# A change to a kernel

A Trainium2 kernel in raw Bass. Each change is traced through the code before it is run; then its result is given, and at the end why.

## The inputs

From the reference program:

~~~python
kernel_name = 'mk_hybrid_d1_jaxref_r4_fb9d23'
~~~

The reference program's inputs, by name, type and shape:

~~~text
L0_attn_a_u: float32 [2, 2048, 256]
L0_attn_a_A_diag: float32 [256]
L0_attn_a_Bmat: float32 [256, 256]
L0_attn_a_Cmat: float32 [256, 256]
L0_attn_a_Dmat: float32 [256, 256]
L0_attn_a_h0: float32 [256]
L0_attn_a_ln_gamma: float32 [256]
L0_attn_a_ln_beta: float32 [256]
L0_attn_b_w_kv_down: float32 [256, 128]
L0_attn_b_w_kv_up: float32 [128, 2048]
L0_attn_b_w_q: float32 [256, 1024]
L0_attn_b_w_out: float32 [1024, 256]
L0_ffn_W_r: float32 [256, 256]
L0_ffn_W_k: float32 [256, 256]
L0_ffn_W_v: float32 [256, 256]
L0_ffn_mu_r: float32 [256]
L0_ffn_mu_k: float32 [256]
~~~

## The kernel

This version passes the check below. Parts that the changes do not touch are left out, as marked.

~~~python
from contextlib import ExitStack
import concourse.bass as bass
from concourse import mybir
ALU = mybir.AluOpType
ACT = mybir.ActivationFunctionType
AX = mybir.AxisListType
F32 = mybir.dt.float32
F32R = mybir.dt.float32r
BF16 = mybir.dt.bfloat16
P = 128
NB, T, C = 2, 2048, 256
CH = C // P
BLK = 512
NBLK = T // BLK
TPB = BLK // P
NT = T // P
NBL = NB * NBLK
NH, DH = 16, 64
NPAIR = NH // 2
RANK = 128
# ... lines 21 to 27 stand in the diff
LEAD = 20
MIX = [(1, 0), (1, 1), (0, 0), (0, 1)]
UNITS = [(b, p, j) for b in range(NB) for p in range(NPAIR) for j in range(NBLK)]
NU = len(UNITS)
STATS_BEFORE = {(0, 1, 0): 1, (1, 2, 0): 0}
class Waits:
    def __init__(self, engine):
        self.engine, self.seen = engine, {}
    def wait_ge(self, sem, value):
        if value > self.seen.get(sem.name, 0):
            self.seen[sem.name] = value
            self.engine.wait_ge(sem, value)
def terms(a, b):
    return [(a[0], b[0]), (a[0], b[1]), (a[1], b[0])]
class Plan:
    def __init__(self):
        self.tasks, self.bank = [], {}
# ... lines 45 to 52 stand in the diff
            for t in range(TPB * (UNITS[idx][2] + 1)):
                self.step_of[idx, t] = len(self.step_of)
        self.freed = [None] * 8
# ... lines 56 to 65 left out
        self.bank[task] = entries
# ... lines 67 to 75 left out
    def add(self, *task):
        kind = task[0]
        self.tasks.append(task)
        self.normal[task] = self.n_normal
        self.kinds[kind] = self.kinds.get(kind, 0) + 1
        self.nth[task] = self.kinds[kind]
        if kind in ("ssm_normal", "turn_normal"):
            self.n_normal += TPB
        elif kind in ("ssm_front", "turn"):
            self.take(task, *self.any_bank(CH))
        elif kind in ("tail_norm", "att_normal"):
            self.n_normal += 2
        elif kind in ("ssm_states", "ssm_output", "update"):
# ... lines 89 to 91 left out
        elif kind in ("x_stats", "g_stats"):
# ... lines 93 to 97 left out
        elif kind in ("query", "key", "value", "turn_max", "latent", "denominators", "turn_tiles", "project"):
            self.take(task, self.one_bank())
        elif kind == "maximum":
            self.take(task, (5, 6))
# ... lines 102 to 107 stand in the diff
            if t:
                self.n_acc += 2 if t == 1 and x0 else 1
            self.acc[idx, t] = self.n_acc
# ... lines 111 to 119 left out
        for task in tasks:
# ... lines 121 to 126 left out
    def mixer_stats(self, b, version, parts):
        return [[(*t, version) for t in piece] for piece in self.seq_stats(b, parts)]
# ... lines 129 to 206 left out
    def need(self, *task):
        if task in self.done:
            return
        self.done.add(task)
        kind = task[0]
        if kind == "turn_tiles":
            _, b, t = task
            if b:
                self.need("query", self.unit_of(b - 1, NPAIR - 1, t // TPB))
            self.need("att_normal", b, t)
        elif kind == "latent":
            _, b, j = task
            if b:
                self.need("key", self.unit_of(b - 1, NPAIR - 1, j))
                self.need("value", self.unit_of(b - 1, NPAIR - 1, j))
            for t in range(j * TPB, (j + 1) * TPB, 2):
                self.need("turn_tiles", b, t)
        elif kind in ("query", "key", "value"):
# ... lines 225 to 230 stand in the diff
            _, idx, c, t = task
# ... lines 232 to 238 stand in the diff
            idx = task[1]
            assert ("minus_max", idx) in self.done
        elif kind == "score":
            self.need("turn_max", task[1])
        elif kind == "take_out" and task[1] >= 2:
            assert ("two_parts", task[1] - 2) in self.done
        elif kind == "two_parts" and task[1]:
            assert ("project", task[1] - 1, 1) in self.done
        elif kind == "weigh":
            _, idx, t = task
            self.need("value", idx - UNITS[idx][2] + t // TPB)
# ... lines 250 to 255 stand in the diff
    def fillers(self):
        out, start = [], self.start
        for idx, (b, p, j) in enumerate(UNITS):
            n, first, at = b * NPAIR + p, idx - j, start[idx]
            early = 8 if p == NPAIR - 1 and b + 1 < NB else 0
            if p == 0:
# ... lines 262 to 269 stand in the diff
        return sorted(out, key=lambda x: x[:2])
    def attention(self):
        self.freed = [None] * 8
        self.add("attention_start")
        self.need("turn_tiles", 0, 0)
        self.add("latent_weights")
        for kind in ("key", "query", "value"):
            self.need(kind, 0)
        steps = list(self.step_of)
# ... lines 279 to 284 stand in the diff
            self.need("maximum", idx, c, t)
            at += 1
            if (c, t) == (UNITS[idx][2], TPB - 1):
                self.need("minus_max", idx)
# ... lines 289 to 296 stand in the diff
                fillers.remove(open_[0])
                self.need(*open_[0][2])
        def output():
            nonlocal divisor
# ... lines 301 to 304 left out
            if divisor is not None and not pieces:
                self.need("scale_out", divisor)
                parts.append(divisor)
                divisor = None
# ... lines 309 to 315 stand in the diff
            maximum()
            if n == 0:
                self.need("turn_tiles", 0, TPB)
            if n == 1:
                self.need("latent", 0, 1)
        self.need("key", 1)
        self.need("query", 1)
# ... lines 323 to 330 stand in the diff
                maximum()
            for step in steps[s:s + 2]:
                self.need("score", *step)
            if at < goal:
# ... lines 335 to 340 left out
            for idx, t in steps[max(0, s - 2):s]:
                self.need("weigh", idx, t)
                self.need("accumulate", idx, t)
                if t == TPB * (UNITS[idx][2] + 1) - 1:
                    self.need("take_out", idx)
# ... lines 346 to 351 stand in the diff
                self.add_all(side.pop(0))
# ... lines 353 to 359 stand in the diff
            fillers = [x for x in fillers if x[2] not in self.done]
        assert at == len(maxima) and not side
def build(nc, u, wA, wF, wKD, wPair, aDiag, h0, gb, mu, out):
    plan = Plan()
    tasks, step_of = plan.tasks, plan.step_of
    with ExitStack() as ctx:
        def sb(where, name, shape, dt=F32):
            return where.enter_context(nc.sbuf_tensor(name, shape, dt))
        def sem(name):
            return ctx.enter_context(nc.semaphore(name))
        scores = ctx.enter_context(nc.psum_tensor("scores", [P, 4, BLK], F32))
        heads_out = ctx.enter_context(nc.psum_tensor("heads_out", [P, BLK], F32))
        two_heads = ctx.enter_context(nc.psum_tensor("two_heads", [P, 2, BLK], F32))
# ... lines 373 to 376 left out
        def bank(task, i=0):
            return banks[plan.bank[task][i][0][0]]
        def free(task, i=0):
            return [(emptied[b], n) for b, n in plan.bank[task][i][1]]
        def full(task, i=0):
            b, n = plan.bank[task][i][2]
            return filled[b], n
        def empty(task, i=0):
            b, n = plan.bank[task][i][2]
            return emptied[b], n
# ... lines 387 to 394 stand in the diff
            sem(s) for s in ("minus_mean_ok", "zeros_ok", "soft_v", "soft_a", "decay_ok"))
        act_gamma, act_beta, not_nan, no_nan, nan_to_num, x_plus_ssm = (
            sem(s) for s in ("act_gamma", "act_beta", "not_nan", "no_nan", "nan_to_num", "x_plus_ssm"))
# ... lines 398 to 410 stand in the diff
        rstd = sb(ctx, "rstd", [P, NB * NT])
        minus_mean = sb(ctx, "minus_mean", [P, NB * NT])
        def channel_weights(where, w):
            return {"w": sb(where, f"wF{w}", [P, 3, CH, C]), "mu": sb(where, f"mu{w}", [P, 2, CH]),
# ... lines 415 to 420 left out
        M = {}
# ... lines 422 to 441 left out
        with ExitStack() as ph:
# ... lines 443 to 448 left out
            wP_raw = sb(ph, "wP_raw", [P, WPC])
            wP_hi = [sb(ph, f"wP_hi{i}", [P, WPC], F32R) for i in range(2)]
            wP_lo = [sb(ph, f"wP_lo{i}", [P, WPC], F32R) for i in range(2)]
# ... lines 452 to 456 left out
            V = [sb(ph, f"V{i}", [P, TPB, P]) for i in range(NVS)]
            prob = [sb(ph, f"prob{i}", [P, 2, BLK]) for i in range(NPROB)]
            kd_raw = prob[NPROB - 1][:, 0, 0:CH * RANK].rearrange("p (c r) -> p c r", c=CH)
            axn = [sb(ph, f"att_xn{i}", [P, C]) for i in range(4)]
# ... lines 461 to 471 stand in the diff
            oT = [sb(ph, f"oT{i}", [P, BLK]) for i in range(2)]
            oT_hi = sb(ph, "oT_hi", [P, BLK], F32R)
            oT_lo = sb(ph, "oT_lo", [P, BLK], F32R)
# ... lines 475 to 482 left out
        def head(h):
            return slice(h * DH, (h + 1) * DH)
# ... lines 485 to 488 left out
        def seq_roots(b, version):
            return plan.roots["inverse_std", "seq", b, b * NT, (b + 1) * NT, version]
# ... lines 491 to 498 left out
        def tensor_program(pe):
            w = Waits(pe)
            def product(dst, pairs, first=True, last=True):
                for n, (l, r) in enumerate(pairs):
                    made = pe.matmul(dst, l, r, start=first and n == 0, stop=last and n == len(pairs) - 1)
                return made
            def transposed(task, normal, xn_of):
                for h in range(CH):
                    for s, v in free(task, h):
# ... lines 508 to 514 stand in the diff
                kind = task[0]
                if kind == "ssm_front":
                    i = task[1]
# ... lines 518 to 527 left out
                elif kind == "ssm_output":
                    i = task[1]
                    s_, x = i % 2, i % 3
# ... lines 531 to 580 left out
                elif kind == "turn_tiles":
# ... lines 582 to 585 left out
                    for h in range(CH):
                        for q in range(2):
                            made = pe.transpose(bank(task)[:, (2 * h + q) * P:(2 * h + q + 1) * P], axn[(t + q) % 4][:, h * P:(h + 1) * P], ident[:, :])
                    made.then_inc(full(task)[0], 1)
                elif kind == "latent":
                    _, b, j = task
                    cols = slice(j * BLK, (j + 1) * BLK)
                    for s, v in free(task):
                        w.wait_ge(s, v)
                    for t in range(j * TPB, (j + 1) * TPB, 2):
                        w.wait_ge(*empty(("turn_tiles", b, t)))
                    w.wait_ge(kd_ok, 1)
# ... lines 598 to 600 left out
                    product(bank(task), pairs).then_inc(full(task)[0], 1)
                elif kind == "query":
                    b, n, j = unit(task[1])
# ... lines 604 to 610 stand in the diff
                    for c in range(CH):
                        pairs += terms(wp(n, c * P, (c + 1) * P), (axT_hi[:, c, cols], axT_lo[:, c, cols]))
                    product(bank(task), pairs).then_inc(full(task)[0], 1)
                elif kind == "key":
                    b, n, j = unit(task[1])
# ... lines 616 to 629 stand in the diff
                        made = product(bank(task)[:, t * P:(t + 1) * P], terms((lat_hi[:, tc], lat_lo[:, tc]), wp(n, 3 * P, 4 * P)))
                    made.then_inc(full(task)[0], 1)
                elif kind == "maximum":
                    _, idx, c, t = task
                    j, q, k = UNITS[idx][2], q_hi[idx % NQ], k_hi[(idx - UNITS[idx][2] + c) % NKS]
                    width = (t + 1) * P if c == j else BLK
                    for s, v in free(task):
# ... lines 637 to 650 stand in the diff
                    for s, v in free(task):
                        w.wait_ge(s, v)
                    w.wait_ge(row_max_ok, idx + 1)
                    for t in range(TPB):
                        made = pe.transpose(bank(task)[:, t * P:(t + 1) * P], row_max[:, t, :, :].rearrange("p a b -> p (a b)"), ident[:, :])
                    made.then_inc(full(task)[0], 1)
                elif kind == "score":
                    _, idx, t = task
                    j = UNITS[idx][2]
                    c, tt = divmod(t, TPB)
                    x0, kc, i, g = tt * P if c == j else 0, slice(tt * P, (tt + 1) * P), idx % NQ, (idx - j + c) % NKS
                    for h in range(2):
                        for s, v in free(task, h):
                            w.wait_ge(s, v)
# ... lines 665 to 677 stand in the diff
                        pe.matmul(bank(task, h)[:, x0:], k_hi[g][head(h), kc], q_lo[i][head(h), x0:], start=False, stop=False)
                    for h in range(2):
                        pe.matmul(bank(task, h)[:, x0:], sel[head(h), :], neg_max[i][head(h), x0:], start=False, stop=True).then_inc(full(task, h)[0], 1)
                elif kind == "weigh":
                    _, idx, t = task
                    j = UNITS[idx][2]
                    c, tt = divmod(t, TPB)
                    x0, step = tt * P if c == j else 0, step_of[idx, t]
# ... lines 686 to 691 stand in the diff
                        made = pe.matmul(heads_out[head(h), x0:], V[(idx - j + c) % NVS][:, tt, head(h)], prob[step % NPROB][:, h, x0:],
                                         start=t == 0, stop=t == TPB * (j + 1) - 1)
                    made.then_inc(weighed, 1)
                elif kind == "denominators":
# ... lines 696 to 698 left out
                    w.wait_ge(acc_ok, plan.acc[last_step(idx)])
                    for h in range(2):
                        made = pe.matmul(bank(task)[head(h), :], ones[:, :], acc[idx % 2][:, h, :], start=True, stop=True)
                    made.then_inc(full(task)[0], 1)
                elif kind == "project":
                    _, idx, half = task
                    n = unit(idx)[1]
# ... lines 706 to 711 stand in the diff
                    made.then_inc(full(task)[0], 1)
        def vector_program(ve):
            w = Waits(ve)
            def split(hi, lo, raw, hi_sem, lo_sem, n):
# ... lines 716 to 723 stand in the diff
                w.wait_ge(minus_mean_ok, n_roots)
                if task[-1] == 3:
                    w.wait_ge(normalised, plan.normal[task])
                ve.bn_stats(stats[:, n % 4, :], src).then_inc(bn_stats, 1)
                w.wait_ge(bn_stats, n + 1)
                ve.bn_aggr(mean_var[:, k, :], stats[:, n % 4, :]).then_inc(bn_aggr, 1)
            n_stats = n_roots = 0
            for task in tasks:
                kind = task[0]
                if kind == "x_stats":
                    _, of, b, k, version = task
# ... lines 735 to 816 left out
                elif kind == "mix_tokens":
                    _, f, i = task
                    s_, xT, mix, done = i % 2, M[f]["xT"], M[f]["mix"], ffn[f]
                    for n, (r, h) in enumerate(MIX):
                        w.wait_ge(done["mix_old"], 4 * i + n + 1)
                        ve.scalar_tensor_tensor(out=mix[:, s_, r, h, :], in0=xT[:, s_, h, 1:BLK + 1], scalar=wgt[f]["mu"][:, r, h:h + 1],
                                                in1=mix[:, s_, r, h, :], op0=ALU.mult, op1=ALU.add).then_inc(done["mix"], 1)
                elif kind == "update":
                    _, f, i = task
                    s_, m_, done = i % 2, M[f], ffn[f]
                    for t0 in range(0, TPB, 2):
                        w.wait_ge(*full(task, t0 // 2))
                        w.wait_ge(*empty(("products", f, i), CH + t0 // 2))
                        w.wait_ge(done["x_plus_ffn"], 2 * (i - 1))
                        ve.tensor_tensor(m_["upd"][:, s_, t0:t0 + 2, :], bank(task, t0 // 2).rearrange("p (t c) -> p t c", c=C),
# ... lines 832 to 861 stand in the diff
                    w.wait_ge(att_xT_hi_ok, (b * NT + t) // 2 + 1)
                    ve.tensor_tensor(axT_lo[:, :, cols], bank(task).rearrange("p (h x) -> p h x", h=CH), axT_hi[:, :, cols], ALU.subtract).then_inc(empty(task)[0], 1)
                elif kind == "latent":
                    _, b, j = task
                    cols = slice(j * BLK, (j + 1) * BLK)
                    w.wait_ge(lat_hi_ok, b * NBLK + j + 1)
                    ve.tensor_tensor(lat_lo[:, cols], bank(task), lat_hi[:, cols], ALU.subtract).then_inc(empty(task)[0], 1)
                elif kind == "query":
                    idx = task[1]
                    w.wait_ge(q_hi_ok, plan.nth[task])
                    ve.scalar_tensor_tensor(out=q_lo[idx % NQ][:, :], in0=bank(task), scalar=DH ** -0.5, in1=q_hi[idx % NQ][:, :],
                                            op0=ALU.mult, op1=ALU.subtract).then_inc(empty(task)[0], 1)
                elif kind == "key":
                    idx = task[1]
                    w.wait_ge(k_hi_ok, plan.nth[task])
                    ve.tensor_tensor(k_lo[idx % NKS][:, :], bank(task), k_hi[idx % NKS][:, :], ALU.subtract).then_inc(empty(task)[0], 1)
                elif kind == "maximum":
                    _, idx, c, t = task
# ... lines 880 to 886 stand in the diff
                    w.wait_ge(*empty(("maximum", idx, j, TPB - 1)))
# ... lines 888 to 898 stand in the diff
                    _, idx, half = task
                    b, p, j = UNITS[idx]
                    k = b * NT + j * TPB + 2 * half
                    w.wait_ge(*full(task))
                    if p:
                        w.wait_ge(*empty(("project", idx - NBLK, half)))
                    ve.tensor_tensor(X[:, k:k + 2, :], X[:, k:k + 2, :], bank(task).rearrange("p (t c) -> p t c", c=C), ALU.add).then_inc(empty(task)[0], 1)
        def scalar_program(ac):
            w = Waits(ac)
            def normalise(dst, src, k):
                return ac.activation(dst, src, ACT.Identity, bias=minus_mean[:, k:k + 1], scale=rstd[:, k:k + 1])
            for task in tasks:
# ... lines 911 to 973 left out
                elif kind == "products":
                    _, f, i = task
# ... lines 976 to 985 left out
                elif kind == "square":
                    _, f, i = task
                    if i >= 2:
                        w.wait_ge(*full(("update", f, i - 2), 1))
                    for m in range(CH):
                        w.wait_ge(*empty(("products", f, i), m))
# ... lines 992 to 997 stand in the diff
                    w.wait_ge(*full(task))
                    if b:
                        w.wait_ge(*full(("query", plan.unit_of(b - 1, NPAIR - 1, t // TPB))))
                    ac.activation(axT_hi[:, :, cols], bank(task).rearrange("p (h x) -> p h x", h=CH), ACT.Copy).then_inc(att_xT_hi_ok, 1)
                elif kind == "latent":
                    _, b, j = task
                    w.wait_ge(*full(task))
                    if b:
                        w.wait_ge(*full(("key", plan.unit_of(b - 1, NPAIR - 1, j))))
# ... lines 1007 to 1026 left out
                elif kind == "turn_max":
                    idx = task[1]
                    w.wait_ge(*full(task))
                    if idx >= NQ:
                        w.wait_ge(*full(("score", *last_step(idx - NQ)), 1))
                    ac.activation(neg_max[idx % NQ][:, :], bank(task), ACT.Copy, scale=-1.0).then_inc(empty(task)[0], 1)
                elif kind == "score":
                    _, idx, t = task
                    step = step_of[idx, t]
                    x0 = P * max(0, t - TPB * UNITS[idx][2])
                    if step >= NPROB:
                        old, was = list(step_of)[step - NPROB]
                        w.wait_ge(weighed, step - NPROB + 1)
                        w.wait_ge(acc_ok, plan.acc[old, max(was, 1)])
                    for h in range(2):
                        w.wait_ge(*full(task, h))
                        ac.activation(prob[step % NPROB][:, h, x0:], bank(task, h)[:, x0:], ACT.Exp).then_inc(empty(task, h)[0], 1)
                elif kind == "take_out":
                    idx = task[1]
                    w.wait_ge(weighed, step_of[last_step(idx)] + 1)
                    if idx >= 2:
                        w.wait_ge(oT_lo_ok, idx - 1)
                    ac.activation(oT[idx % 2][:, :], heads_out[:, :], ACT.Copy).then_inc(oT_raw_ok, 1)
                elif kind == "denominators":
# ... lines 1051 to 1053 left out
                    ac.activation(rden[:, :], bank(task), ACT.Copy).then_inc(empty(task)[0], 1)
                elif kind == "two_parts":
                    idx = task[1]
                    w.wait_ge(oT_ok, idx + 1)
                    if idx:
                        w.wait_ge(*full(("project", idx - 1, 1)))
# ... lines 1060 to 1071 stand in the diff
                    k = task[1]
                    m = k // 2
                    two = nrm[:, m % 2, :, :]
                    w.wait_ge(normalised, plan.normal[task] + 2)
                    w.wait_ge(small_in, 48)
                    po.tensor_tensor(two, two, gamma_beta[:, 0:1, :].broadcast_to([P, 2, C]), ALU.mult).then_inc(act_gamma, 1)
                    w.wait_ge(act_gamma, m + 1)
                    po.tensor_tensor(two, two, gamma_beta[:, 1:2, :].broadcast_to([P, 2, C]), ALU.add).then_inc(act_beta, 1)
                elif kind == "tail_add":
# ... lines 1081 to 1083 left out
                    po.tensor_tensor(X[:, k:k + 2, :], X[:, k:k + 2, :], clp[:, m % 2, :, :], ALU.add).then_inc(x_plus_ssm, 1)
                elif kind == "channel_start":
                    w.wait_ge(*empty(att_end))
                elif kind == "update":
                    _, f, i = task
                    for t0 in range(0, TPB, 2):
                        k = i * TPB + t0
                        w.wait_ge(*empty(task, t0 // 2))
# ... lines 1092 to 1111 stand in the diff
                        continue
                    step = step_of[idx, t]
                    x0 = P * max(0, t - TPB * UNITS[idx][2])
# ... lines 1115 to 1120 stand in the diff
                        old = prob[(step - 1) % NPROB]
                        po.tensor_tensor(total[:, :, x0:], old[:, :, x0:], new[:, :, x0:], ALU.add).then_inc(acc_ok, 1)
                        if x0:
                            po.tensor_copy(total[:, :, 0:x0], old[:, :, 0:x0]).then_inc(acc_ok, 1)
                    else:
                        w.wait_ge(acc_ok, plan.acc[idx, t - 1])
                        po.tensor_tensor(total[:, :, x0:], total[:, :, x0:], new[:, :, x0:], ALU.add).then_inc(acc_ok, 1)
# ... lines 1128 to 1134 stand in the diff
                    w.wait_ge(oT_hi_ok, idx + 1)
                    po.tensor_tensor(oT_lo[:, :], oT[idx % 2][:, :], oT_hi[:, :], ALU.subtract).then_inc(oT_lo_ok, 1)
        def sync_program(sp):
            w = Waits(sp)
            def load_x(i):
                sp.dma_start(X[:, i * TPB:(i + 1) * TPB, :],
                             u[i * BLK:(i + 1) * BLK, :].rearrange("(t p) c -> p t c", p=P)).then_inc(x_in[i], 16)
# ... lines 1142 to 1151 left out
            for task in tasks:
                kind = task[0]
                if kind == "attention_start":
                    w.wait_ge(ffn["a"]["x_plus_ffn"], 2 * NBL)
                    sp.dma_start(kd_raw[:, :, :], wKD).then_inc(kd_in, 16)
# ... lines 1157 to 1163 stand in the diff
                    sp.dma_start(wgt["b"]["mu"][:, :, :], mu).then_inc(mu_in, 16)
                    sp.dma_start(wgt["b"]["w"][:, :, :, :], wF).then_inc(wF_in, 16)
                elif kind == "update" and task[1] == "b":
                    i = task[2]
                    w.wait_ge(ffn["b"]["x_plus_ffn"], 2 * i + 2)
                    sp.dma_start(out[i * BLK:(i + 1) * BLK, :].rearrange("(t p) c -> p t c", p=P),
                                 X[:, i * TPB:(i + 1) * TPB, :]).then_inc(stored, 16)
# ... lines 1171 to 1208 left out
~~~

## The check

Each version is built for the chip and then run in the instruction-level simulator with its race detector on. The run must end, and the outputs must be finite and agree with the reference within bounds. A version can fail by a data race, a semaphore race, a deadlock, NaN or inf, wrong values, a read of memory that it has not written, or a refusal by the build. The simulator fills memory that was never written with NaN and refuses most reads of bytes that still belong to an earlier tile.

## Change 1, to the kernel above

~~~diff
--- before.py
+++ after.py
@@ -21,7 +21,8 @@
 EPS = 1e-5
 CLAMP = 1e6
 MASKED = -3.0e38
-WPC = 2 * P + P + P + C
+WQKV = 2 * P + P + P
+WPC = WQKV + C
 NPROB = 4
 NQ = 4
 NKS, NVS = 7, 6
@@ -45,8 +46,8 @@
         self.normal, self.stats, self.roots, self.acc = {}, {}, {}, {}
         self.n_normal = self.n_stats = self.n_roots = self.n_acc = self.step = self.turn = 0
         self.count = [0] * 8
-        self.in_steps, self.done = False, set()
-        self.kinds, self.nth = {}, {}
+        self.in_steps, self.done, self.chores = False, set(), []
+        self.kinds, self.nth, self.masked = {}, {}, {}
         self.start, self.step_of = [], {}
         for idx in range(NU):
             self.start.append(len(self.step_of))
@@ -102,6 +103,8 @@
         elif kind == "score":
             n = 2 * (self.step_of[task[1:]] % 2)
             self.take(task, (n,), (n + 1,))
+        elif kind == "mask":
+            self.masked[task[1:]] = self.nth[task]
         elif kind == "accumulate":
             _, idx, t = task
             x0 = P * max(0, t - TPB * UNITS[idx][2])
@@ -225,6 +228,8 @@
             b, p, j = UNITS[task[1]]
             self.need("latent", b, j)
             self.need("load_pair", b * NPAIR + p)
+            while chores := [x for x in self.chores if x[0] == "pair_lo"]:
+                self.chore(chores[0])
             if kind == "query" and task[1] >= NQ:
                 assert ("score", task[1] - NQ, TPB * (UNITS[task[1] - NQ][2] + 1) - 1) in self.done
         elif kind == "maximum":
@@ -232,7 +237,11 @@
             self.need("query", idx)
             self.need("key", idx - UNITS[idx][2] + c)
         elif kind == "load_pair" and task[1] >= 2:
+            assert all((k, (task[1] - 1) * NBLK - 1) in self.done for k in ("query", "key", "value"))
+        elif kind == "load_out" and task[1] >= 2:
             assert ("project", (task[1] - 1) * NBLK - 1, 1) in self.done
+        elif kind == "project":
+            assert ("load_out", UNITS[task[1]][0] * NPAIR + UNITS[task[1]][1]) in self.done
         elif kind == "minus_max" and task[1]:
             self.need("turn_max", task[1] - 1)
         elif kind == "turn_max":
@@ -250,6 +259,11 @@
         self.add(*task)
         if kind == "turn_tiles" and task[2] + 2 < NT:
             self.need("att_normal", task[1], task[2] + 2)
+        if kind == "load_pair":
+            self.chores += [("pair_lo", task[1], i) for i in range(2)]
+    def chore(self, task):
+        self.chores.remove(task)
+        self.need(*task)
     @staticmethod
     def unit_of(b, p, j):
         return (b * NPAIR + p) * NBLK + j
@@ -262,8 +276,6 @@
                 for t in range(j * TPB, (j + 1) * TPB, 2):
                     out.append((at - LEAD - 18, at - LEAD - 7, ("turn_tiles", b, t)))
                 out.append((at - LEAD - 16, at - LEAD - 6, ("latent", b, j)))
-            if j == 0:
-                out.append((at - LEAD - 9, at - LEAD - 9, ("load_pair", n)))
             out.append((max(start[idx - 3] if idx >= NQ else -99, at - LEAD - 8), at - LEAD - 2, ("query", idx)))
             out.append((max(start[first] + 4 if j == 3 else start[first] - LEAD - 8, at + TPB * j - LEAD - 10 - early), at + TPB * j - LEAD - 4, ("key", idx)))
             out.append((max(start[first] + 4 if j >= 2 else start[first] - LEAD - 8, at + TPB * j - 14 - early), at + TPB * j - 3 - early, ("value", idx)))
@@ -279,6 +291,8 @@
         maxima = [(idx, c, t) for idx, (_, _, j) in enumerate(UNITS) for c in range(j + 1) for t in range(TPB)]
         fillers, side, at, s = self.fillers(), [], 0, -2
         ended, divisor, pieces, parts = [], None, [], []
+        loads = [(start_of - LEAD - 14, ("load_pair", n)) for n, start_of in enumerate(self.start[::NBLK])]
+        loads += [(start_of - 10, ("load_out", n)) for n, start_of in enumerate(self.start[::NBLK])]
         def maximum():
             nonlocal at
             idx, c, t = maxima[at]
@@ -289,8 +303,12 @@
                 fillers.append((s + 2, self.start[idx] - 4, ("turn_max", idx)))
             invert()
         def invert():
-            if pieces:
-                self.need("invert", divisor, pieces.pop(0))
+            if self.chores:
+                self.chore(self.chores[0])
+            else:
+                for _ in range(2 if UNITS[divisor or 0][2] in (0, 3) else 1):
+                    if pieces:
+                        self.need("invert", divisor, pieces.pop(0))
         def filler(latest):
             open_ = sorted((x for x in fillers if x[0] <= s and x[2] not in self.done), key=lambda x: x[1])
             if open_ and open_[0][1] <= latest:
@@ -309,7 +327,7 @@
             if divisor is None and ended and ended[0][0] <= s:
                 divisor = ended.pop(0)[1]
                 self.need("denominators", divisor)
-                pieces.extend(range(TPB))
+                pieces.extend(range(2 * TPB))
                 return True
             return False
         for n in range(TPB):
@@ -323,8 +341,11 @@
         self.need("turn_max", 0)
         self.in_steps = True
         for s in range(0, len(steps) + 2, 2):
+            for load in sorted(x for x in loads if x[0] <= s):
+                loads.remove(load)
+                self.need(*load[1])
             for b in [STATS_BEFORE[UNITS[i]] for i in range(NU) if s == self.start[i] and UNITS[i] in STATS_BEFORE]:
-                side += self.mixer_stats(b, 2 if b else 3, NBLK)
+                side += self.mixer_stats(b, 2 if b else 3, NT)
             urgent = max([self.start[i] + TPB * (UNITS[i][2] + 1) for i in range(NU) if self.start[i] <= s + 4])
             goal = min(len(maxima), max(urgent, min(s + 2 + LEAD, at + 3)))
             if at < goal:
@@ -346,6 +367,9 @@
                     ended.append((s + 2, idx))
             if at < goal:
                 maximum()
+            for idx, t in steps[s:s + 2]:
+                if t >= TPB * UNITS[idx][2]:
+                    self.need("mask", idx, t)
             if not output():
                 filler(s + 8)
             if side:
@@ -353,7 +377,7 @@
         self.in_steps = False
         while fillers or ended or parts or divisor is not None:
             s += 2
-            for _ in range(TPB):
+            for _ in range(2 * TPB):
                 invert()
             output()
             filler(10 ** 6)
@@ -387,8 +411,8 @@
         x_in = [sem(f"x_in{i}") for i in range(NBL)]
         small_in, wA_in, mu_in, wF_in, kd_in, wP_in, stored = (
             sem(s) for s in ("small_in", "wA_in", "mu_in", "wF_in", "kd_in", "wP_in", "stored"))
-        ident_zero, ident_ok, att_fill, att_const, mask_rows = (
-            sem(s) for s in ("ident_zero", "ident_ok", "att_fill", "att_const", "mask_rows"))
+        ident_zero, ident_ok, att_fill, att_const, masked = (
+            sem(s) for s in ("ident_zero", "ident_ok", "att_fill", "att_const", "masked"))
         bn_stats, bn_aggr, normalised, var_eps, root, rstd_ok = (
             sem(s) for s in ("bn_stats", "bn_aggr", "normalised", "var_eps", "root", "rstd_ok"))
         minus_mean_ok, zeros_ok, soft_v, soft_a, decay_ok = (
@@ -398,13 +422,13 @@
         mu_ok = sem("mu_ok")
         ffn = {w: {s: sem(f"{s}_{w}") for s in ("edge", "mix_old", "mix", "relu", "kact", "x_plus_ffn")}
                for w in "ab"}
-        kd_hi_ok, kd_ok, wP_hi_ok, wP_ok = (sem(s) for s in ("kd_hi_ok", "kd_ok", "wP_hi_ok", "wP_ok"))
+        kd_hi_ok, kd_ok, wP_hi_ok, wP_ok, wO_hi_ok, wO_ok = (
+            sem(s) for s in ("kd_hi_ok", "kd_ok", "wP_hi_ok", "wP_ok", "wO_hi_ok", "wO_ok"))
         att_xT_hi_ok, lat_hi_ok, q_hi_ok, k_hi_ok = (sem(s) for s in ("att_xT_hi_ok", "lat_hi_ok", "q_hi_ok", "k_hi_ok"))
         row_max_ok, weighed, acc_ok, oT_raw_ok, inverted, oT_ok, oT_hi_ok, oT_lo_ok = (
             sem(s) for s in ("row_max_ok", "weighed", "acc_ok", "oT_raw_ok", "inverted", "oT_ok", "oT_hi_ok", "oT_lo_ok"))
         X = sb(ctx, "X", [P, NB * NT, C])
         ident = sb(ctx, "ident", [P, P])
-        ident16 = sb(ctx, "ident16", [P, P], BF16)
         mean_var = sb(ctx, "mean_var", [P, NB * NT, 2])
         stats = sb(ctx, "stats", [P, 4, 6])
         std = sb(ctx, "std", [P, NB * NT])
@@ -461,11 +485,7 @@
             acc = [sb(ph, f"acc{i}", [P, 2, BLK]) for i in range(2)]
             ones = sb(ph, "ones", [P, DH])
             sel = sb(ph, "sel", [P, P], F32R)
-            maskQ = sb(ph, "maskQ", [P, P])
-            maskK = sb(ph, "maskK", [P, P])
-            unit_rows = sb(ph, "unit_rows", [P, 2, P], F32R)
-            maskQ_rows = sb(ph, "maskQ_rows", [P, 2, P], F32R)
-            maskK_rows = sb(ph, "maskK_rows", [P, 2, P], F32R)
+            mask = sb(ph, "mask", [P, BLK])
             part_max = sb(ph, "part_max", [P, TPB, 2, NBLK])
             row_max = sb(ph, "row_max", [P, TPB, 2, DH])
             rden = sb(ph, "rden", [P, BLK])
@@ -508,7 +528,7 @@
                         w.wait_ge(s, v)
                     for t in range(TPB):
                         w.wait_ge(normalised, plan.normal[normal] + t + 1)
-                        w.wait_ge(ident_ok, 2)
+                        w.wait_ge(ident_ok, 1)
                         made = pe.transpose(bank(task, h)[:, t * P:(t + 1) * P], xn_of(t)[:, h * P:(h + 1) * P], ident[:, :])
                     made.then_inc(full(task, h)[0], 1)
             for task in tasks:
@@ -604,7 +624,7 @@
                     cols = slice(j * BLK, (j + 1) * BLK)
                     for s, v in free(task):
                         w.wait_ge(s, v)
-                    w.wait_ge(wP_ok, n + 1)
+                    w.wait_ge(wP_ok, 2 * (n + 1))
                     for t in range(j * TPB, (j + 1) * TPB, 2):
                         w.wait_ge(*empty(("turn_tiles", b, t)))
                     pairs = []
@@ -616,14 +636,14 @@
                     cols = slice(j * BLK, (j + 1) * BLK)
                     for s, v in free(task):
                         w.wait_ge(s, v)
-                    w.wait_ge(wP_ok, n + 1)
+                    w.wait_ge(wP_ok, 2 * (n + 1))
                     w.wait_ge(*empty(("latent", b, j)))
                     product(bank(task), terms(wp(n, 2 * P, 3 * P), (lat_hi[:, cols], lat_lo[:, cols]))).then_inc(full(task)[0], 1)
                 elif kind == "value":
                     b, n, j = unit(task[1])
                     for s, v in free(task):
                         w.wait_ge(s, v)
-                    w.wait_ge(wP_ok, n + 1)
+                    w.wait_ge(wP_ok, 2 * (n + 1))
                     w.wait_ge(*empty(("latent", b, j)))
                     for t in range(TPB):
                         tc = slice(j * BLK + t * P, j * BLK + (t + 1) * P)
@@ -637,14 +657,8 @@
                         w.wait_ge(s, v)
                     w.wait_ge(*empty(("query", idx)))
                     w.wait_ge(*empty(("key", idx - j + c)))
-                    w.wait_ge(mask_rows, 12)
                     for h in range(2):
-                        made = pe.matmul(two_heads[:, h, 0:width], q[head(h), t * P:(t + 1) * P], k[head(h), 0:width], start=True, stop=c != j)
-                    if c == j:
-                        for a in range(2):
-                            for h in range(2):
-                                made = pe.matmul(two_heads[:, h, t * P + a * DH:width], unit_rows[head(h), a, :], maskQ_rows[head(h), a, a * DH:],
-                                                 start=False, stop=a == 1)
+                        made = pe.matmul(two_heads[:, h, 0:width], q[head(h), t * P:(t + 1) * P], k[head(h), 0:width], start=True, stop=True)
                     made.then_inc(full(task)[0], 1)
                 elif kind == "turn_max":
                     idx = task[1]
@@ -665,13 +679,9 @@
                     w.wait_ge(*empty(("query", idx)))
                     w.wait_ge(*empty(("turn_max", idx)))
                     w.wait_ge(*empty(("key", idx - j + c)))
+                    w.wait_ge(att_const, 3)
                     for h in range(2):
                         pe.matmul(bank(task, h)[:, x0:], k_hi[g][head(h), kc], q_hi[i][head(h), x0:], start=True, stop=False)
-                    if c == j:
-                        for a in range(2):
-                            for h in range(2):
-                                pe.matmul(bank(task, h)[:, x0:x0 + (a + 1) * DH], unit_rows[head(h), a, :], maskK_rows[head(h), a, 0:(a + 1) * DH],
-                                          start=False, stop=False)
                     for h in range(2):
                         pe.matmul(bank(task, h)[:, x0:], k_lo[g][head(h), kc], q_hi[i][head(h), x0:], start=False, stop=False)
                     for h in range(2):
@@ -686,6 +696,8 @@
                     for h in range(2):
                         w.wait_ge(*empty(("score", idx, t), h))
                     w.wait_ge(*empty(("value", idx - j + c)))
+                    if c == j:
+                        w.wait_ge(masked, plan.masked[idx, t])
                     if t == 0:
                         w.wait_ge(oT_raw_ok, idx)
                     for h in range(2):
@@ -706,6 +718,7 @@
                     for s, v in free(task):
                         w.wait_ge(s, v)
                     w.wait_ge(oT_lo_ok, idx + 1)
+                    w.wait_ge(wO_ok, n + 1)
                     for q in range(2):
                         cs = slice((2 * half + q) * P, (2 * half + q + 1) * P)
                         made = product(bank(task)[:, q * C:(q + 1) * C], terms((oT_hi[:, cs], oT_lo[:, cs]), wp(n, 4 * P, 4 * P + C)))
@@ -716,8 +729,6 @@
                 ve.tensor_copy(hi, raw).then_inc(hi_sem, 1)
                 w.wait_ge(hi_sem, n)
                 ve.tensor_tensor(lo, raw, hi, ALU.subtract).then_inc(lo_sem, 1)
-            def normalise(dst, src, k):
-                ve.tensor_scalar(dst, src, mean_var[:, k, 0:1], rstd[:, k:k + 1], ALU.subtract, ALU.mult).then_inc(normalised, 1)
             def tile_stats(task, k, src):
                 n = plan.stats[task]
                 w.wait_ge(bn_aggr, n - 3)
@@ -832,30 +843,18 @@
                                          m_["gate"][:, s_, t0:t0 + 2, :], ALU.mult).then_inc(empty(task, t0 // 2)[0], 1)
                 elif kind == "attention_start":
                     w.wait_ge(ffn["a"]["x_plus_ffn"], 2 * NBL)
-                    w.wait_ge(att_const, 4)
-                    for a in range(2):
-                        for h in range(2):
-                            for rows, whole in ((unit_rows, ident), (maskQ_rows, maskQ), (maskK_rows, maskK)):
-                                ve.tensor_copy(rows[head(h), a, :], whole[head(a), :]).then_inc(mask_rows, 1)
                 elif kind == "latent_weights":
                     w.wait_ge(kd_in, 16)
                     split(kd_hi[:, :, :], kd_lo[:, :, :], kd_raw[:, :, :], kd_hi_ok, kd_ok, 1)
-                elif kind == "load_pair":
+                elif kind == "pair_lo":
+                    _, n, i = task
+                    cols = slice(i * 2 * P, (i + 1) * 2 * P)
+                    w.wait_ge(wP_hi_ok, n + 1)
+                    ve.tensor_tensor(wP_lo[n % 2][:, cols], wP_raw[:, cols], wP_hi[n % 2][:, cols], ALU.subtract).then_inc(wP_ok, 1)
+                elif kind == "load_out":
                     n = task[1]
-                    s_ = n % 2
-                    w.wait_ge(wP_in, 16 * (n + 1))
-                    if n >= 2:
-                        w.wait_ge(*full(("project", (n - 1) * NBLK - 1, 1)))
-                    split(wP_hi[s_][:, :], wP_lo[s_][:, :], wP_raw[:, :], wP_hi_ok, wP_ok, n + 1)
-                elif kind == "att_normal":
-                    _, b, t = task
-                    w.wait_ge(rstd_ok, seq_roots(b, 2))
-                    if t >= 4:
-                        w.wait_ge(*full(("turn_tiles", b, t - 4)))
-                    elif b:
-                        w.wait_ge(*full(("turn_tiles", b - 1, NT - 4 + t)))
-                    for k in (t, t + 1):
-                        normalise(axn[k % 4][:, :], X[:, b * NT + k, :], b * NT + k)
+                    w.wait_ge(wO_hi_ok, n + 1)
+                    ve.tensor_tensor(wP_lo[n % 2][:, WQKV:], wP_raw[:, WQKV:], wP_hi[n % 2][:, WQKV:], ALU.subtract).then_inc(wO_ok, 1)
                 elif kind == "turn_tiles":
                     _, b, t = task
                     cols = slice(t * P, (t + 2) * P)
@@ -880,7 +879,14 @@
                     width = (t + 1) * P if c == UNITS[idx][2] else BLK
                     w.wait_ge(*full(task))
                     w.wait_ge(row_max_ok, idx)
-                    ve.reduce_max(part_max[:, t, :, c:c + 1], two_heads[:, :, 0:width], AX.X).then_inc(empty(task)[0], 1)
+                    if c == UNITS[idx][2]:
+                        w.wait_ge(att_const, 1)
+                        for h in range(2):
+                            made = ve.tensor_tensor_reduce(out=two_heads[:, h, 0:width], in0=two_heads[:, h, 0:width], in1=mask[:, BLK - width:], scale=1.0,
+                                                           scalar=MASKED, op0=ALU.add, op1=ALU.max, accum_out=part_max[:, t, h, c:c + 1])
+                    else:
+                        made = ve.reduce_max(part_max[:, t, :, c:c + 1], two_heads[:, :, 0:width], AX.X)
+                    made.then_inc(empty(task)[0], 1)
                 elif kind == "minus_max":
                     idx = task[1]
                     j = UNITS[idx][2]
@@ -888,11 +894,11 @@
                     if idx:
                         w.wait_ge(*full(("turn_max", idx - 1)))
                     else:
-                        w.wait_ge(att_fill, 6)
+                        w.wait_ge(att_fill, 5)
                     ve.reduce_max(row_max[:, :, :, 0:1], part_max[:, :, :, 0:j + 1], AX.X).then_inc(row_max_ok, 1)
                 elif kind == "invert":
                     _, idx, i = task
-                    cols = slice(i * P, (i + 1) * P)
+                    cols = slice(i * DH, (i + 1) * DH)
                     w.wait_ge(*empty(("denominators", idx)))
                     ve.reciprocal(rden[:, cols], rden[:, cols]).then_inc(inverted, 1)
                 elif kind == "project":
@@ -992,6 +998,28 @@
                         ac.activation(M[f]["kact"][:, i % 2, m, :], M[f]["relu"][:, m, :], ACT.Square).then_inc(ffn[f]["kact"], 1)
                 elif kind == "attention_start":
                     w.wait_ge(ffn["a"]["x_plus_ffn"], 2 * NBL)
+                elif kind == "load_pair":
+                    n = task[1]
+                    w.wait_ge(wP_in, 16 * (n + 1))
+                    if n >= 2:
+                        for made in ("query", "key", "value"):
+                            w.wait_ge(*full((made, (n - 1) * NBLK - 1)))
+                    ac.activation(wP_hi[n % 2][:, 0:WQKV], wP_raw[:, 0:WQKV], ACT.Copy).then_inc(wP_hi_ok, 1)
+                elif kind == "load_out":
+                    n = task[1]
+                    w.wait_ge(wP_in, 16 * (n + 1))
+                    if n >= 2:
+                        w.wait_ge(*full(("project", (n - 1) * NBLK - 1, 1)))
+                    ac.activation(wP_hi[n % 2][:, WQKV:], wP_raw[:, WQKV:], ACT.Copy).then_inc(wO_hi_ok, 1)
+                elif kind == "att_normal":
+                    _, b, t = task
+                    w.wait_ge(minus_mean_ok, seq_roots(b, 2))
+                    if t >= 4:
+                        w.wait_ge(*full(("turn_tiles", b, t - 4)))
+                    elif b:
+                        w.wait_ge(*full(("turn_tiles", b - 1, NT - 4 + t)))
+                    for k in (t, t + 1):
+                        normalise(axn[k % 4][:, :], X[:, b * NT + k, :], b * NT + k).then_inc(normalised, 1)
                 elif kind == "turn_tiles":
                     _, b, t = task
                     cols = slice(t * P, (t + 2) * P)
@@ -1060,12 +1088,10 @@
                     ac.activation(oT_hi[:, :], oT[idx % 2][:, :], ACT.Copy).then_inc(oT_hi_ok, 1)
         def gpsimd_program(po):
             w = Waits(po)
-            for m in (ident, ident16):
-                po.memset(m[:, :], 0.0).then_inc(ident_zero, 1)
-            w.wait_ge(ident_zero, 2)
-            for m in (ident, ident16):
-                po.affine_select(out=m[:, :], in_=m[:, :], compare_op=ALU.not_equal, fill=1.0, base=0,
-                                 pattern=[[-1, P]], channel_multiplier=1).then_inc(ident_ok, 1)
+            po.memset(ident[:, :], 0.0).then_inc(ident_zero, 1)
+            w.wait_ge(ident_zero, 1)
+            po.affine_select(out=ident[:, :], in_=ident[:, :], compare_op=ALU.not_equal, fill=1.0, base=0,
+                             pattern=[[-1, P]], channel_multiplier=1).then_inc(ident_ok, 1)
             for task in tasks:
                 kind = task[0]
                 if kind == "tail_norm":
@@ -1092,20 +1118,24 @@
                         po.tensor_tensor(X[:, k:k + 2, :], X[:, k:k + 2, :], M[f]["upd"][:, i % 2, t0:t0 + 2, :], ALU.add).then_inc(ffn[f]["x_plus_ffn"], 1)
                 elif kind == "attention_start":
                     w.wait_ge(ffn["a"]["x_plus_ffn"], 2 * NBL)
-                    po.memset(maskQ[:, :], 0.0).then_inc(att_fill, 1)
-                    po.memset(maskK[:, :], 0.0).then_inc(att_fill, 1)
-                    w.wait_ge(att_fill, 2)
-                    po.affine_select(out=maskQ[:, :], in_=maskQ[:, :], compare_op=ALU.is_ge, fill=MASKED, base=0,
-                                     pattern=[[-1, P]], channel_multiplier=1).then_inc(att_const, 1)
-                    po.affine_select(out=maskK[:, :], in_=maskK[:, :], compare_op=ALU.is_ge, fill=MASKED, base=0,
-                                     pattern=[[1, P]], channel_multiplier=-1).then_inc(att_const, 1)
+                    po.memset(mask[:, :], 0.0).then_inc(att_fill, 1)
+                    w.wait_ge(att_fill, 1)
+                    po.affine_select(out=mask[:, :], in_=mask[:, :], compare_op=ALU.is_ge, fill=MASKED, base=BLK - P,
+                                     pattern=[[-1, BLK]], channel_multiplier=1).then_inc(att_const, 1)
                     po.memset(ones[:, :], 1.0).then_inc(att_fill, 1)
                     po.memset(sel[:, :].bitcast(F32), 0.0).then_inc(att_fill, 1)
                     po.memset(row_max[:, :, 0, :], 0.0).then_inc(att_fill, 1)
                     po.memset(row_max[:, :, 1, :], 0.0).then_inc(att_fill, 1)
-                    w.wait_ge(att_fill, 6)
+                    w.wait_ge(att_fill, 5)
                     for h in range(2):
                         po.memset(sel[h * DH:h * DH + 1, :].bitcast(F32), 1.0).then_inc(att_const, 1)
+                elif kind == "mask":
+                    _, idx, t = task
+                    x0, at = P * (t - TPB * UNITS[idx][2]), prob[step_of[idx, t] % NPROB]
+                    for h in range(2):
+                        w.wait_ge(*empty(("score", idx, t), h))
+                    po.affine_select(out=at[:, :, x0:x0 + P], in_=at[:, :, x0:x0 + P], compare_op=ALU.is_ge, fill=0.0, base=0,
+                                     pattern=[[0, 2], [1, P]], channel_multiplier=-1).then_inc(masked, 1)
                 elif kind == "accumulate":
                     _, idx, t = task
                     if t == 0:
@@ -1115,6 +1145,8 @@
                     total, new = acc[idx % 2], prob[step % NPROB]
                     for h in range(2):
                         w.wait_ge(*empty(("score", idx, t), h))
+                    if t >= TPB * UNITS[idx][2]:
+                        w.wait_ge(masked, plan.masked[idx, t])
                     if t == 1:
                         if idx >= 2:
                             w.wait_ge(*full(("denominators", idx - 2)))
@@ -1128,7 +1160,7 @@
                 elif kind == "scale_out":
                     idx = task[1]
                     w.wait_ge(oT_raw_ok, idx + 1)
-                    w.wait_ge(inverted, TPB * (idx + 1))
+                    w.wait_ge(inverted, 2 * TPB * (idx + 1))
                     po.tensor_tensor(oT[idx % 2][:, :], oT[idx % 2][:, :], rden[:, :], ALU.mult).then_inc(oT_ok, 1)
                 elif kind == "two_parts":
                     idx = task[1]
@@ -1157,7 +1189,8 @@
                     sp.dma_start(wP_raw[:, :], wPair[0]).then_inc(wP_in, 16)
                 elif kind == "load_pair" and task[1]:
                     n = task[1]
-                    w.wait_ge(wP_ok, n)
+                    w.wait_ge(wP_ok, 2 * n)
+                    w.wait_ge(wO_ok, n)
                     sp.dma_start(wP_raw[:, :], wPair[n % NPAIR]).then_inc(wP_in, 16)
                 elif kind == "channel_start" and task[1] == "b":
                     w.wait_ge(*empty(att_end))
~~~

### Trace

1. Inventory in diff order.
- WPC is split into WQKV=512 plus C=256. Plan gains `chores` and `masked`.
- `need` flushes `pair_lo` and gains asserts for `load_pair`, `load_out` and `project`. The `load_pair` filler gives way to a timed `loads` list.
- Inversion goes to 8 pieces and stats to NT parts. A `mask` task is added after each diagonal score.
- `mask_rows` gives way to `masked`, and `wO_hi_ok`/`wO_ok` are new. ident16 and the five mask tensors go; mask [P,512] comes.
- PE: `ident_ok` threshold 1, `wP_ok` threshold 2(n+1), mask matmuls removed, new waits on `att_const`, `masked` and `wO_ok`.
- VE: `pair_lo`, `load_out`, `tensor_tensor_reduce` into two_heads (banks 5, 6), `att_fill` 5, 64-column invert.
- ACT: `load_pair`, `load_out`, `att_normal`. Pool: constants and `mask`. SP: reload waits.

2. Space. Five mask tensors held 512+512+3*1024=4096 bytes per partition, and ident16 held 256. The new mask holds 2048, so the total shrinks.

3. Maximum mask geometry. The fill keeps 384+p-x>=0. With t=0, width=128 and the slice starts at x=384, giving z<=p. With t=1, width=256 and the slice starts at 256: the first 128 columns are kept, then z<=p. With t=3 the whole mask is used. Partition is query and column is key, so this is causal. -3e38 plus a score stays inside fp32.

4. Is `tensor_tensor_reduce` legal there? One input is PSUM and the other SBUF; the output is fp32 PSUM. The Trainium skill's PSUM page allows one PSUM tensor input and 4-byte writes, so both hold. Only h=1 increments, but ScalarE and VectorE queues are strict FIFO, so its increment follows h=0. `part_max` is read in minus_max after `empty(maximum, idx, j, 3)`, which comes from h=1. The next matmul into banks 5 and 6 has start=True, so written bits left by earlier groups do not matter.

5. Constants. `att_fill` receives mask 1, ones, sel and two row_max fills: 5, as waited. `att_const` receives the affine_select first, then two sel rows: 3. VE's wait for 1 is met by the select, which precedes the others on Pool. The removed `mask_rows` wait also covered sel and ones on PE. Score now waits for `att_const` 3, and Pool issues the two sel rows only after `att_fill` 5, so ones is covered for `denominators`. turn_max is covered through `row_max_ok`.

6. Probability mask. It keeps query-key>=0 over [P,2,P] at x0, and later columns need no mask. Unit j=0: masks for t=0 and 1 follow their scores in one iteration; weigh and accumulate come in the next. Counts are 1,2,3,4, in Pool order. Accumulate t=1 reads old prob (t=0) after waiting for masked 2, which includes 1. For j=3, t=12..15 are masked. Slot reuse at step+4 waits for `weighed` and `acc_ok`, both later than `masked`. An unmasked exponential might be large, since the maximum excludes those keys; the select replaces it with 0 before any sum, and no printed figure suggests overflow.

7. Weight slots. Pair length is 4+8+12+16=40 steps. load_pair n falls at start_n-34, load_out n at start_n-10. For n=1 that is step 6, while load_out 0 runs at s=0. SP waits for `wP_ok` 2 and `wO_ok` 1, both produced by earlier tasks. For n=2, step 46: ACT overwrites slot 0 columns 0:512 after query, key and value of unit 3; weigh forces value 3 by about step 38, so the assert holds. load_out 2 at step 70 wants project 3, whose unit ends near 40. The last, n=15, follows the same spacing.

8. Could raw be overwritten early? `pair_lo` follows `wP_hi_ok`, and load_out's subtract follows `wO_hi_ok`, so SP's two waits cover both engines' reads. `pair_lo` 0 and 1 increment `wP_ok` by two per pair, matching 2(n+1). Each query, key or value flushes pending chores first, so the PE wait always has an earlier producer. Output columns have their own `wO_ok` n+1.

9. att_normal on ACT. It now reads rstd and minus_mean, waiting for `minus_mean_ok` at seq_roots; tile_stats uses the same scale for that semaphore. The writer lines are left out. Two increments match n_normal += 2. axn tile t reuses the slot of t-4 after its transposes. The VE project add into X formerly shared the queue with this read. The chain is normalised, turn_tiles, query, score, weigh, project, full, which covers the same j's tiles. Version-3 stats wait for `normalised`.

10. Inversion. Eight pieces of 64 cover 512, and `scale_out` waits for 8(idx+1). A divisor with j=3 runs during a four-step unit at two per call, needing four calls; j=1 has a twelve-step unit. Asserts on take_out leave a further unit's slack. Sixteen stats parts take 32 steps from 40, before step about 282, and from 400, before 640. seq_stats is left out.

11. Do cycles appear? Every new wait in ACT, VE, PE, Pool and SP names a task earlier in the one list or, in `load_pair` and `load_out`, another engine's part of the same task. ident has one increment and a threshold of 1; left-out lines could hold another threshold, which the print does not show.

12. No fault is found. The riskiest new access is ACT's overwrite of `wP_hi[n % 2][:, 0:WQKV]`, closed by the three waits on `full((made, (n - 1) * NBLK - 1))`. The moved X read is closed by the chain to `full(project)`. The forecast is a pass, with remaining doubt on the schedule asserts and the unprinted helpers.

Verdict before the run: it passes the check (chance of passing: 80 in 100).

### Result

The version produced NaN or inf.

~~~text
NonfiniteError: dt.float32@scores_set:[[2048, 128], [1, 512]]_acted has 8 nonfinite elements, 0.01220703125%
~~~

## Trying a fix

The name and 0.01220703125% (8 of 128*512) fit ScalarE's `ACT.Exp` on one whole `scores` bank, likely a diagonal tile with `x0` 0. Step 6 raised the large exponential but trusted Pool's later select. The maximum adds `mask`, so future keys are excluded from `neg_max`; deleting the `maskK_rows` matmuls left those keys' scores unmasked. A difference above about 88 makes Exp infinite before the `mask` task runs. The repair must bound the exponent first. VectorE can do it in PSUM: cap columns `x0:x0 + P` at 60 after `full(task, h)`, and let ScalarE wait for that. Allowed scores lie near or below 0, so they stay as they are. Including future keys in the maximum instead could underflow allowed terms. Later columns hold no future key.

~~~diff
--- before.py
+++ after.py
@@ -421,4 +421,5 @@
             sem(s) for s in ("act_gamma", "act_beta", "not_nan", "no_nan", "nan_to_num", "x_plus_ssm"))
         mu_ok = sem("mu_ok")
+        score_capped = sem("score_capped")
         ffn = {w: {s: sem(f"{s}_{w}") for s in ("edge", "mix_old", "mix", "relu", "kact", "x_plus_ffn")}
                for w in "ab"}
@@ -897,4 +898,12 @@
                         w.wait_ge(att_fill, 5)
                     ve.reduce_max(row_max[:, :, :, 0:1], part_max[:, :, :, 0:j + 1], AX.X).then_inc(row_max_ok, 1)
+                elif kind == "score":
+                    _, idx, t = task
+                    if t >= TPB * UNITS[idx][2]:
+                        x0 = P * (t - TPB * UNITS[idx][2])
+                        for h in range(2):
+                            w.wait_ge(*full(task, h))
+                            ve.tensor_scalar(bank(task, h)[:, x0:x0 + P], bank(task, h)[:, x0:x0 + P], 60.0, MASKED,
+                                             ALU.min, ALU.max).then_inc(score_capped, 1)
                 elif kind == "invert":
                     _, idx, i = task
@@ -1069,4 +1078,6 @@
                     for h in range(2):
                         w.wait_ge(*full(task, h))
+                        if t >= TPB * UNITS[idx][2]:
+                            w.wait_ge(score_capped, 2 * plan.masked[idx, t] + h - 1)
                         ac.activation(prob[step % NPROB][:, h, x0:], bank(task, h)[:, x0:], ACT.Exp).then_inc(empty(task, h)[0], 1)
                 elif kind == "take_out":
~~~

Exp of at most 60 is finite, and Pool's select still zeroes future keys. Diagonal scores and masks share one order, so heads 0 and 1 wait for counts 2m-1 and 2m. VectorE waits only for PE's same task, ScalarE for VectorE, and the bank's next matmul for ScalarE, so no cycle or race appears. One semaphore is added and no memory. The remaining risks are a left-out name, the unprinted `ALU.min`, and a second fault behind this one. Chance of passing: 83 in 100.

The patched version passed the check.

The pass confirms that bounding diagonal scores before `ACT.Exp` removes the nonfinite result; the patched version was not run on a chip. The patch cures the overflow and keeps Pool's `mask` task. It gives up the direct handover from PE to ScalarE on diagonal tiles, since VectorE now stands between them. The value 60.0 and the added `score_capped` waits were not tested apart. No other `ACT.Exp` is printed, and the tiles that skip the cap hold no future key.

## Why change 1 failed

The deciding rule is what the check's message shows: an activation's own result must be finite, even when a later instruction replaces it. Before the change, the `maskK_rows` matmuls put about -3e38 on future keys in PSUM, so their exponentials were 0 and the bound that the row maximum gives the other keys was enough.

On a chip the select would likely write 0 over each inf before `weigh` and `accumulate`, so probably only the checker objects (not run).

The trace in hindsight. Step 6 went wrong. It saw the hazard, "An unmasked exponential might be large, since the maximum excludes those keys", then closed it with "the select replaces it with 0 before any sum, and no printed figure suggests overflow". Absence of a figure bounds nothing, and replacement before the sum answers wrong values, not a check that rejects inf in an activation's own result.

The failing version showed it: `score` adds only `neg_max` through `sel`, and `ac.activation(..., ACT.Exp)` then ran with nothing between. The patched version puts a cap there.

Step 12's "No fault is found" is therefore false, and it ranked the `wP_hi` overwrite as the riskiest access when the exponential was the greater risk. The byte counts in step 2, the mask geometry in step 3, the semaphore totals in step 5 and the load steps in step 7 recount correctly. Step 10's "four calls" omits that `invert` serves `self.chores` first, so a call may handle no piece.

To carry over. When a softmax mask moves from before the exponential to after it, check that every element exponentiated still has a bounded exponent, through the subtracted maximum or through a cap as in the patch. Clearing the result later does not satisfy a check on intermediate values.
